# A change to a kernel

A Trainium2 kernel in raw Bass. Each change is traced through the code before it is run; then its result is given, and at the end why.

## The inputs

From the reference program:

~~~python
kernel_name = 'mk_conv_preact_d2_conv_nchw256_23fb9d'
~~~

The reference program's inputs, by name, type and shape:

~~~text
x: float32 [16, 256, 64, 64]
L0_conv_base_kernel: float32 [8, 32, 32, 3, 3]
L0_conv_ap_w1: float32 [64, 256]
L0_conv_ap_b1: float32 [64]
L0_conv_ap_w2: float32 [8, 64]
L0_conv_ap_b2: float32 [8]
L0_conv_meta_w1: float32 [64, 256]
L0_conv_meta_b1: float32 [64]
L0_conv_meta_w2: float32 [256, 64]
L0_conv_meta_b2: float32 [256]
L1_conv_Wq: float32 [256, 256]
L1_conv_bq: float32 [256]
L1_conv_Wkv: float32 [512, 256]
L1_conv_bkv: float32 [512]
L1_conv_Wproj: float32 [256, 256]
L1_conv_bproj: float32 [256]
L1_conv_dwc_w: float32 [32, 1, 5, 5]
L1_conv_dwc_b: float32 [32]
L1_conv_scale_param: float32 [1, 1, 256]
~~~

## The kernel

This version passes the check below. Parts that the changes do not touch are left out, as marked.

~~~python
import concourse.bass as bass
from concourse import mybir
from contextlib import ExitStack
def conv_then_focused_attention(
    nc: bass.Bass,
    xp: bass.AP,
    xr: bass.AP,
    conv_w: bass.AP,
    mlp_w1: bass.AP,
    mlp_b1: bass.AP,
    mlp_w2: bass.AP,
    mlp_b2: bass.AP,
    wqkv: bass.AP,
    bqkv: bass.AP,
    head_scale: bass.AP,
    wproj: bass.AP,
    bproj: bass.AP,
    bproj_patch: bass.AP,
    toeplitz: bass.AP,
    dw_taps: bass.AP,
    dw_b: bass.AP,
    mats: bass.AP,
    mask: bass.AP,
    out: bass.AP,
):
    f32, f16 = mybir.dt.float32, mybir.dt.float16
    ALU = mybir.AluOpType
    ACT = mybir.ActivationFunctionType
    AX = mybir.AxisListType
    RMAX = bass.bass_isa.ReduceOp.max
    B, C, N = out.shape[0], out.shape[1], out.shape[2] * out.shape[3]
    P = 128
    HALVES = C // P
    UNIT = 512
    NU = N // UNIT
    TPU = UNIT // P
    NT = N // P
    HD = 32
    HEADS = C // HD
    HPH = HEADS // HALVES
    TAPS = 9
    GROUPS = 8
    GPH = GROUPS // HALVES
    PW = 34
    PLANE = 33 * PW
    PIX = N // 4
    PAIRS = 2 * NU
    XS = 64.0
    GN_EPS = 1e-5
    FOCUS_EPS = 1e-6
    TINY = 1e-30
    KVC = P + HPH
    QUARTER_PI = 0.7853981633974483
    HALF_PI = 1.5707963267948966
    ctx = ExitStack()
    with ctx:
        def sb(name, shape, dt=f32):
            return ctx.enter_context(nc.sbuf_tensor(name, shape, dt))
        def pb(name):
            return ctx.enter_context(nc.psum_tensor(name, [P, 512], f32))
        def sem(name):
            return ctx.enter_context(nc.semaphore(name))
        x1 = nc.dram_tensor("x1", (B, C, 4, PIX), f32).ap()
        XHL = sb("XHL", [P, 2, HALVES, N], f16)
        V = sb("V", [P, HD, 2, NT * HEADS], f16)
        FM = V[:, :, :, :].rearrange("p c a n -> p (c a n)").bitcast(f32).rearrange("p (c n) -> p c n", c=HD)
        TP = sb("TP", [P, HD, 3, 2, P], f16)
        WQ = sb("WQ", [P, 2, HALVES, 3 * C], f16)
        BQ = sb("BQ", [P, 3 * C], f16)
        ONES = sb("ONES", [P, P], f16)
        WP = sb("WP", [P, 2, HALVES, C], f16)
        FL = sb("FL", [P, C])
        BD = sb("BD", [P, GPH, 2 * HALVES, 2, 4 * 2 * HD], f16)
        NOT = sb("NOT", [32, P + 2], f16)
        KB = sb("KB", [P, HALVES, TAPS, HD])
        ROT = sb("ROT", [P, HALVES, TAPS, HD])
        RHL = sb("RHL", [P, 2, 2, HALVES, 2, 3, 2 * HD], f16)
        RTMP = RHL[:, :, :, :, :, :, :].rearrange("p v a h s y n -> p (v a h s y n)").bitcast(f32)[
# ... lines 79 to 81 left out
        MATS = sb("MATS", [P, 3, P])
        ID, GM, SAME = (MATS[:, i, :] for i in range(3))
        MASK = sb("MASK", [P, GPH])
        KVS = sb("KVS", [P, HALVES, KVC])
        COEF = sb("COEF", [P, TAPS, HALVES * TAPS])
        WK = sb("WK", [P, 3 * PLANE])
        K2 = WK[:, 1024:2048].rearrange("p (a n) -> p a n", a=2)
        K3 = WK[:, 2048:3072].rearrange("p (a n) -> p a n", a=2)
        S = WK[:, :].bitcast(f16).rearrange("p (g a n) -> p g a n", g=3, a=2)
        SG = S.rearrange("p g a (r c) -> p g a r c", c=PW)
        VT = sb("VT", [P, 2, 2, HALVES, P + 2])
        QT = VT[:, :, :, :, :].rearrange("p a b c d -> p (a b c d)")[:, 0:1024].rearrange(
            "p (a h n) -> p a h n", a=2, h=HALVES)
        XP = sb("XP", [P, 3, PLANE])
        XG = XP[:, :, :].rearrange("p s (r c) -> p s r c", c=PW)
        U = XP[:, :, 0:2 * UNIT].rearrange("p s (h m y x) -> p s h m y x", h=HALVES, m=4, y=4)
        UF = XP[:, :, 0:2 * UNIT].rearrange("p s (h n) -> p s h n", h=HALVES)
        XR = sb("XR", [P, 4, PIX])
        O = XR[:, 0, :].rearrange("p (a n) -> p a n", a=2)
        OT = XR[:, 1, :].bitcast(f16).rearrange("p (a h n) -> p a h n", a=2, h=HALVES)
        R = XR[:, 2:4, :].rearrange("p s (h m n) -> p s h m n", h=HALVES, m=4)
        B1 = sb("B1", [P, 1])
        B2 = sb("B2", [P, 2, HALVES])
        BP = sb("BP", [P, HALVES])
        BPC = sb("BPC", [P, GROUPS])
        DWB = sb("DWB", [P, HD])
        CK = sb("CK", [P, 2])
        XX = sb("XX", [P, 2, HALVES, TAPS])
        XY = sb("XY", [P, 2, HALVES, TAPS])
        ST = sb("ST", [P, 2, GROUPS, 2, 6])
        MV = sb("MV", [P, 2, GROUPS, 2])
        GS = sb("GS", [P, 7, GROUPS])
        MEAN, DEV, SPREAD, VAR, ROOT, STD, RSTD = (GS[:, i, :] for i in range(7))
        SB = sb("SB", [P, 2, 3, GROUPS])
        PR0 = sb("PR0", [P, 2, GROUPS])
        POOLED = sb("POOLED", [P, HALVES])
        MODM = sb("MODM", [P, HALVES, GPH])
        MODC = sb("MODC", [P, GROUPS])
        PR = sb("PR", [P, 3, HALVES])
        SC1, BI1, BSC = (PR[:, i, :] for i in range(3))
        HID = sb("HID", [P, 3])
        ZB = sb("ZB", [P, 4, HALVES])
        SIN = sb("SIN", [P, 3, HALVES])
        TT = sb("TT", [P, 2, HALVES, TAPS])
        TU = sb("TU", [P, 2, HALVES, TAPS])
        TW = sb("TW", [P, 3, 2, HALVES * TAPS])
        S2 = sb("S2", [P, TPU])
        S6 = sb("S6", [P, TPU])
        RATIO = sb("RATIO", [P, 2, TPU])
        NORM = sb("NORM", [P, TPU])
        Z = sb("Z", [P, 2, HEADS])
        SCAL = sb("SCAL", [P, 24])
        def col(i):
            return SCAL[:, i:i + 1]
# ... lines 136 to 138 left out
        F = [pb("F0"), pb("F1")]
        VAB = ctx.enter_context(nc.psum_tensor("VAB", [P, 2, 512], f32))
        VA = [VAB[:, 0, :], VAB[:, 1, :]]
        T = [pb("T0"), pb("T1")]
        PP = pb("PP")
        DW = [F[0], F[1], VA[0], VA[1]]
        SM = pb("SM")
# ... lines 146 to 180 left out
        wr_rdy = sem("wr_rdy")
        cx_main, cx_rdy, ch_rdy, cl_rdy = sem("cx_main"), sem("cx_rdy"), sem("ch_rdy"), sem("cl_rdy")
        xn_rdy, h_rdy, l_rdy = sem("xn_rdy"), sem("h_rdy"), sem("l_rdy")
        conv_full, x1_rdy = sem("conv_full"), sem("x1_rdy")
# ... lines 185 to 196 left out
        VLO_CR, FM_CR, O_CR, OL_CR, Y_CR = 2, 4, 2, 2, 2
        AT_CR, OUT_CR, QT_CR = 1, 1, 1
        N_W = 15
        Y_OUT = 16 * HALVES
        X1_IN = 16 * 4
        N_CHAIN = (19, 23)
        N_ROT = 27
        N_WR = 14
        block = ctx.enter_context(nc.Block())
        VF = V[:, :, :, :].rearrange("p c a n -> p (c a n)").bitcast(f32)
# ... lines 207 to 211 left out
        W_A, W_B, W_C, W_D, W_E, W_F = (VF[:, 4096 + 256 * i:4352 + 256 * i] for i in range(6))
# ... lines 213 to 216 left out
        TS = XHL[:, :, :, :].rearrange("p a h n -> p (a h n)").bitcast(f32)[:, 0:CH2 * 3 * P]
        CHUNKS = CH2 * 3 * P // 512
        TPM = TP[:, :, :, :, :].rearrange("p c k a n -> p (c k) a n")
        def alive(u):
            return lambda d: 0 <= 2 * u + d < PAIRS
        def carry(eng):
            eng.sem_inc(carried, 1)
        IN_SLOT = (3, 3, 2)
        def planes_in(c, g):
            return 16 * (IN_SLOT[g % 3] * c + g // 3 + 1)
        def stats_in(c, g, first=False):
            return 16 * ((0 if first else 4 * c - 2) + g // 4 + 1)
        def residual_in(c, g, last=False):
            return 16 * (4 * c + (2 if last else 4) + g // 4 + 1)
# ... lines 231 to 251 left out
            def load_planes(c, g):
                sp.dma_start(XP[:, g % 3, :], xp[bass.ds(c, 1), g, :, :].rearrange("b p n -> (b p) n")
                             ).then_inc(xp_in[g % 3], 16)
            def load_pixels(c, g):
                sp.dma_start(XR[:, g % 4, :], xr[bass.ds(c, 1), g, :, :].rearrange("b p n -> (b p) n")
                             ).then_inc(xr_in[g % 4], 16)
            def load_unit(c, u):
                for h in range(HALVES):
                    sp.dma_start(UF[:, u % 3, h, :].rearrange("p (m n) -> p m n", m=4),
                                 x1u[bass.ds(c, 1), :, h, :, P * u:P * (u + 1)].rearrange("b p m n -> (b p) m n")
                                 ).then_inc(u_in[u % 3], 16)
            def load_residual(b, u):
                sp.wait_ge(y_out[u % 2], Y_OUT * (b * NU // 2 + u // 2 + OUT_CR))
                carry(sp)
                for h in range(HALVES):
                    sp.dma_start(R[:, u % 2, h, :, :],
                                 x1u[bass.ds(b, 1), :, h, :, P * u:P * (u + 1)].rearrange("b p m n -> (b p) m n")
                                 ).then_inc(r_in[u % 2], 16)
            def store_x1(c, g):
                sp.wait_ge(shifted, GROUPS * c + g + 1)
                carry(sp)
                for m in range(4):
                    sp.dma_start(x1[bass.ds(c, 1), HD * g:HD * (g + 1), m, :].rearrange("b c n -> (b c) n"),
                                 XR[HD * m:HD * (m + 1), g % 4, :]).then_inc(x1_out[g % 4], 16)
            def store(b, u):
                for h in range(HALVES):
                    sp.wait_ge(y_rdy, (b * NU + u) * HALVES + h + 1 + Y_CR)
                    carry(sp)
                    sp.dma_start(ov[bass.ds(b, 1), :, h, :, P * u:P * (u + 1)].rearrange("b p m n -> (b p) m n"),
                                 R[:, u % 2, h, :, :]).then_inc(y_out[u % 2], 16)
            def weights(c, first):
                sp.wait_ge(wr_rdy, N_WR * (c + 1))
                carry(sp)
                if not first:
                    sp.wait_ge(conv_full, 2 * GROUPS * c)
                    carry(sp)
                for j in range(GPH):
                    for p in range(4):
                        iy = 2 * HD * (1 - p // 2)
                        sp.dma_start(BD[32 * p:32 * p + 32, j, :, :, iy:iy + 6 * HD].rearrange(
                            "p a s n -> p (a s) n"), RHL[32 * j:32 * j + 32, p % 2].rearrange(
                            "p a h s y n -> p (a h s) (y n)")).then_inc(wt_in, 16)
# ... lines 294 to 308 left out
            def first_units(c):
                for s in range(4):
                    sp.wait_ge(x1_out[s], 2 * X1_IN * (c + 1))
                    carry(sp)
                sp.wait_ge(cl_rdy, GROUPS * (c + 1))
                carry(sp)
                for u in range(3):
                    load_unit(c, u)
            def next_unit(c, u):
                if u + 3 < NU:
                    sp.wait_ge(l_rdy, 2 * NU * c + HALVES * (u + 1))
                    carry(sp)
                    load_unit(c, u + 3)
            def first_planes(c):
                for g in range(3):
                    load_planes(c, g)
# ... lines 325 to 394 left out
            batch(B - 2, 1)
            batch(B - 1, 0)
            for s in range(2):
                sp.wait_ge(y_out[s], Y_OUT * (B * NU // 2 + OUT_CR))
                carry(sp)
        @block.gpsimd
        def _(pool):
            g_ = nc.gpsimd
            steps = [0]
            pool.wait_ge(set_dve, 1)
            g_.partition_all_reduce(SCAL[:, 0:4], S6[:, 0:4], P, RMAX).then_inc(set_pool, 1)
            pool.wait_ge(ready, 1)
            def link(c, ins):
                steps[0] += 1
                ins.then_inc(rot_chain, 1)
                pool.wait_ge(rot_chain, c * N_ROT + steps[0])
                carry(pool)
            def rotation(c):
                steps[0] = 0
                pool.wait_ge(trig_rdy, 3 * (c + 1))
                carry(pool)
                def of_angle(row):
                    return row.unsqueeze(3).broadcast_to([P, 2, HALVES, TAPS])
                cos = SIN[:, 1:2, :].broadcast_to([P, 2, HALVES])
                link(c, g_.tensor_tensor(TT[:, :, :, :], XX[:, :, :, :], of_angle(cos), ALU.mult))
                link(c, g_.tensor_tensor(TU[:, :, :, :], XY[:, :, :, :], of_angle(SIN[:, 0:3:2, :]), ALU.mult))
                link(c, g_.tensor_tensor(TT[:, :, :, :], TT[:, :, :, :], TU[:, :, :, :], ALU.add))
                tt = TT[:, :, :, :].rearrange("p k h t -> p k (h t)")
                link(c, g_.tensor_scalar(TW[:, 0], tt, -1.0, 0.0, ALU.mult, ALU.max))
                link(c, g_.tensor_scalar(TW[:, 2], tt, 0.0, None, ALU.max))
                link(c, g_.tensor_tensor(TW[:, 1], TW[:, 0], TW[:, 2], ALU.add))
                link(c, g_.tensor_scalar(TW[:, 1], TW[:, 1], -1.0, 1.0, ALU.mult, ALU.add))
                for jy in range(3):
                    wy = TW[:, jy, 1, :].unsqueeze(1).broadcast_to([P, 3, HALVES * TAPS])
                    link(c, g_.tensor_tensor(COEF[:, 3 * jy:3 * jy + 3, :], wy, TW[:, :, 0, :], ALU.mult))
                for j in range(TAPS):
                    cj = COEF[:, j, :].rearrange("p (h t) -> p h t", h=HALVES).unsqueeze(3).broadcast_to(
                        [P, HALVES, TAPS, HD])
                    kj = KB[:, :, j, :].unsqueeze(2).broadcast_to([P, HALVES, TAPS, HD])
                    dst = ROT if j == 0 else RTMP
                    link(c, g_.tensor_tensor(dst[:, :, :, :], cj, kj, ALU.mult))
                    if j:
                        link(c, g_.tensor_tensor(ROT[:, :, :, :], ROT[:, :, :, :], RTMP[:, :, :, :], ALU.add))
                assert steps[0] == N_ROT, steps
                rot = ROT[:, :, :, :].rearrange("p h (y x) o -> p h y x o", y=3)
                cells = RHL[:, :, :, :, :, :, :].rearrange("p v a h s y (x o) -> p v a h s y x o", x=2)
                g_.memset(cells[:, 0, :, :, 0, :, 0, :].rearrange("p a h y o -> p (a h) y o"), 0.0).then_inc(wr_rdy, 1)
                g_.memset(cells[:, 1, :, :, 1, :, 1, :].rearrange("p a h y o -> p (a h) y o"), 0.0).then_inc(wr_rdy, 1)
                for px in range(2):
                    for t in range(3):
                        s, x = divmod(t + 1 - px, 2)
                        g_.tensor_copy(cells[:, px, 0, :, s, :, x, :], rot[:, :, :, t, :]).then_inc(wr_rdy, 1)
                pool.wait_ge(wr_rdy, N_WR * c + 8)
                carry(pool)
                for px in range(2):
                    for t in range(3):
                        s, x = divmod(t + 1 - px, 2)
                        g_.tensor_tensor(cells[:, px, 1, :, s, :, x, :], rot[:, :, :, t, :],
                                         cells[:, px, 0, :, s, :, x, :], ALU.subtract).then_inc(wr_rdy, 1)
            def conv_inputs(c):
                for g in range(GROUPS):
                    pool.wait_ge(ch_rdy, GROUPS * c + g + 1)
                    carry(pool)
                    g_.tensor_tensor(S[:, g % 3, 1, :], XP[:, g % 3, :], S[:, g % 3, 0, :], ALU.subtract
                                     ).then_inc(cl_rdy, 1)
            def attn_input(c, u, h):
                pool.wait_ge(h_rdy, c * 2 * NU + HALVES * u + h + 1)
                carry(pool)
                at = slice(u * UNIT, (u + 1) * UNIT)
                lo, hi = (XHL[:, a, h, at].rearrange("p (y m x) -> p y m x", y=4, m=4) for a in (1, 0))
                g_.tensor_tensor(lo, U[:, u % 3, h].rearrange("p m y x -> p y m x"), hi, ALU.subtract
                                 ).then_inc(l_rdy, 1)
            def add_depthwise(b, u, p):
                m = b * PAIRS + 2 * u + p
                pool.wait_ge(z_rdy, 4 * m + 4)
                carry(pool)
                o = O[:, p, :].rearrange("p (t c e) -> p t c e", t=2, c=HD)
                fm = FM[:, :, bass.ds((u * TPU + 2 * p) * HEADS, 2 * HEADS)].rearrange("p c (t e) -> p t c e", t=2)
                g_.tensor_tensor(o, o, fm, ALU.add).then_inc(o_rdy, 2)
            def ones():
                g_.memset(VT[:, :, :, :, P:P + 1], 1.0).then_inc(ones_rdy, 1)
            def batch(b, last):
                if not last:
                    rotation(b + 1)
                    conv_inputs(b + 1)
                pool.wait_ge(fm_rdy, HD * (b + 1) + FM_CR)
                for u in range(1, NU + 1):
                    for p in range(2):
                        add_depthwise(b, u - 1, p)
                        if not last and u >= 3:
                            attn_input(b + 1, u - 3, p)
                if not last:
                    pool.wait_ge(attn_full, (b + 1) * NT + AT_CR)
                    carry(pool)
                    ones()
                    for u in (NU + 1, NU + 2):
                        for p in range(2):
                            attn_input(b + 1, u - 3, p)
            ones()
            rotation(0)
            conv_inputs(0)
            for u in range(NU):
                for h in range(HALVES):
                    attn_input(0, u, h)
            with pool.Fori(0, B - 1) as b:
                batch(b, False)
            batch(B - 1, True)
        @block.vector
        def _(dve):
            v = nc.vector
            steps = [0, 0, 0]
            def setup(ins):
                steps[2] += 1
                ins.then_inc(set_chain, 1)
                dve.wait_ge(set_chain, steps[2])
            for t in (ONES, BQ, KVS, BD, HID, NOT):
                setup(v.memset(t[:], XS if t is ONES else 0.0))
            setup(v.memset(CK[:, :], HALF_PI))
            for t in range(TAPS):
                for k in range(2):
                    value = float((t % 3, t // 3)[k] - 1)
                    setup(v.memset(XX[:, k, :, t:t + 1], value))
                    setup(v.memset(XY[:, 1 - k, :, t:t + 1], value))
            for s, n in ((x1_rdy, X1_CR), (f_max, MAX_CR), (f_cube, CUBE_CR), (v_lo, VLO_CR), (o_rdy, O_CR),
                         (ol_rdy, OL_CR), (cube_used, USED_CR),
# ... lines 520 to 560 left out
            def over(dst, src, top):
                setup(v.tensor_scalar(dst, src, TINY, None, ALU.max))
                setup(v.reciprocal(dst, dst))
                if top != 1.0:
                    setup(v.tensor_scalar(dst, dst, top, None, ALU.mult))
# ... lines 566 to 604 left out
            def link(c, layer, ins):
                steps[layer] += 1
                ins.then_inc(chain[layer], 1)
                dve.wait_ge(chain[layer], c * N_CHAIN[layer] + steps[layer])
            def deviations(c, layer):
                s_rdy = (s0_rdy, s1_rdy)[layer]
                dve.wait_ge(s_rdy, 2 * GROUPS * (c + 1))
                carry(dve)
                for g in range(GROUPS):
                    ins = v.bn_aggr(MV[:, layer, g, :], ST[:, layer, g, :, :].rearrange("p q s -> p (q s)"))
                    if g < GROUPS - 1:
                        steps[layer] += 1
                        ins.then_inc(chain[layer], 1)
                link(c, layer, ins)
                v.tensor_copy(DEV, MV[:, layer, :, 0]).then_inc(mean_rdy[layer], 1)
            def spreads(c, layer):
                dve.wait_ge(mean_mm[layer], c + 1)
                link(c, layer, v.tensor_copy(MEAN, SM[:, 0:8]))
                link(c, layer, v.tensor_tensor(DEV, DEV, MEAN, ALU.subtract))
                link(c, layer, v.tensor_tensor(SPREAD, DEV, DEV, ALU.mult))
                v.tensor_tensor(SPREAD, SPREAD, MV[:, layer, :, 1], ALU.add).then_inc(spread_rdy[layer], 1)
            def variance(c, layer):
                dve.wait_ge(spread_mm[layer], c + 1)
                v.tensor_scalar(VAR, SM[:, 8:16], GN_EPS, None, ALU.add).then_inc(var_rdy[layer], 1)
            def scale_and_bias(c, layer):
                dve.wait_ge(root_rdy[layer], c + 1)
                link(c, layer, v.reciprocal(STD, ROOT))
                link(c, layer, v.tensor_tensor(STD, STD, VAR, ALU.mult))
                link(c, layer, v.tensor_tensor(STD, STD, ROOT, ALU.add))
                link(c, layer, v.tensor_scalar(STD, STD, 0.5, None, ALU.mult))
                link(c, layer, v.reciprocal(RSTD, STD))
                sc, bi, dev = (SB[:, layer, i, :] for i in range(3))
                link(c, layer, v.tensor_scalar(sc, RSTD, XS, None, ALU.mult))
                link(c, layer, v.scalar_tensor_tensor(bi, MEAN, -1.0, sc, ALU.mult, ALU.mult))
                if layer == 0:
                    v.tensor_tensor(dev, DEV, RSTD, ALU.mult).then_inc(patch_rdy, 1)
                else:
                    for j in range(GPH):
                        r = slice(32 * j, 32 * j + 32)
                        ins = v.tensor_copy(PR[r, 0:2, :], SB[r, 1, 0:2, :].rearrange(
                            "p i (h g) -> p i h g", h=HALVES)[:, :, :, j])
                        if j < GPH - 1:
                            steps[1] += 1
                            ins.then_inc(chain[1], 1)
                    link(c, 1, ins)
                    link(c, 1, v.tensor_tensor(BSC, BP[:, :], SC1, ALU.mult))
                    v.tensor_tensor(BI1, BI1, BSC, ALU.subtract).then_inc(norm_rdy[1], 1)
            def channel_means(c):
                dve.wait_ge(patch_mm, c + 1)
                for j in range(GPH):
                    r = slice(32 * j, 32 * j + 32)
                    v.tensor_copy(POOLED[r, :], SM[r, 16 + j:24:GPH]).then_inc(pooled_rdy, 1)
            def hidden(c):
                dve.wait_ge(hid_mm, c + 1)
                link(c, 0, v.tensor_tensor(HID[:, 2:3], SM[:, 48:49], B1[:, :], ALU.add))
                for k in range(2):
                    r = slice(64 * k, 64 * k + 64)
                    v.tensor_scalar(HID[r, k:k + 1], HID[r, 2:3], 0.0, None, ALU.max).then_inc(hid_rdy, 1)
            def heads(c):
                dve.wait_ge(z_mm, c + 1)
                v.tensor_tensor(ZB[:, 0:2, :], SM[:, 52:56].rearrange("p (h k) -> p k h", k=2), B2[:, :, :],
                                ALU.add).then_inc(zb_rdy, 1)
            def modulation(c):
                dve.wait_ge(trig_rdy, 3 * (c + 1))
                v.scalar_tensor_tensor(MODM[:, :, :], ZB[:, 3, :].unsqueeze(2).broadcast_to([P, HALVES, GPH]), conv_fac,
                                       MASK[:, :].unsqueeze(1).broadcast_to([P, HALVES, GPH]), ALU.mult, ALU.mult
                                       ).then_inc(mod_rdy, 1)
            def modulation_back(c):
                dve.wait_ge(mod_mm, c + 1)
                v.tensor_copy(MODC[:, :], SM[:, 56:64]).then_inc(modc_rdy, 1)
            def take_norms(c):
                v.tensor_copy(PR0[:, :, :], SB[:, 0, 0:2, :]).then_inc(norm_rdy[0], 1)
            def pixel_stats(c, first=False):
                for g in range(GROUPS):
                    dve.wait_ge(xr_in[g % 4], stats_in(c, g, first))
                    carry(dve)
                    for q in range(2):
                        v.bn_stats(ST[:, 0, g, q, :], XR[:, g % 4, UNIT * q:UNIT * (q + 1)]).then_inc(s0_rdy, 1)
            def high(c, g):
                dve.wait_ge(cx_rdy, GROUPS * c + g + 1)
                if g >= 3:
                    dve.wait_ge(conv_full, 2 * (GROUPS * c + g - 3) + 2)
                v.tensor_copy(S[:, g % 3, 0, :], XP[:, g % 3, :]).then_inc(ch_rdy, 1)
            def conv_steps(c, first, last, stages):
                if not first:
                    dve.wait_ge(cube_used, (c - 1) * 2 * PAIRS + PAIRS + USED_CR)
                    dve.wait_ge(modc_rdy, c + 1)
                for g in range(3):
                    high(c, g)
                for g in range(GROUPS):
                    dve.wait_ge(xr_in[g % 4], residual_in(c, g, last))
                    for q in range(2):
                        n = 2 * (GROUPS * c + g) + q
                        dve.wait_ge(conv_full, n + 1)
                        if q == 1 and g + 3 < GROUPS:
                            high(c, g + 3)
                        tile = XR[:, g % 4, UNIT * q:UNIT * (q + 1)]
                        v.scalar_tensor_tensor(tile, VA[q], MODC[:, g:g + 1], tile, ALU.mult, ALU.add
                                               ).then_inc(x1_rdy, 1)
                        dve.wait_ge(x1_rdy, n + 1 + X1_CR)
                        v.bn_stats(ST[:, 1, g, q, :], tile).then_inc(s1_rdy, 1)
                    next(stages)()
            def attn_input(c, u, h, first):
                if not first:
                    dve.wait_ge(f_full, (c - 1) * 2 * PAIRS + PAIRS + 2 * (u + 1))
                dve.wait_ge(xn_rdy, c * 2 * NU + HALVES * u + h + 1)
                hi = XHL[:, 0, h, u * UNIT:(u + 1) * UNIT].rearrange("p (y m x) -> p y m x", y=4, m=4)
                v.tensor_copy(hi, U[:, u % 3, h].rearrange("p m y x -> p y m x")).then_inc(h_rdy, 1)
            def floor_max(n, p):
                dve.wait_ge(f_full, n + 1)
                fl = FL[:, :].unsqueeze(1).broadcast_to([P, 2, C])
                f = F[p][:, :].rearrange("p (t n) -> p t n", t=2)
                v.tensor_tensor(f, f, fl, ALU.max).then_inc(f_max, 1)
            def cube(n, p):
                dve.wait_ge(f_sq, 2 * (n + 1))
                dve.wait_ge(cube_used, n + 1)
                dve.wait_ge(f_six, 2 * n + 2)
                v.tensor_tensor(K3[:, p, :], K2[:, p, :], F[p][:, :], ALU.mult).then_inc(f_cube, 1)
            def ratio(n, p, a, b):
                cs = slice(2 * p, 2 * p + 2)
                dve.wait_ge(f_six, 2 * (n + 1) + SIX_CR)
                v.reciprocal(RATIO[:, 1, cs], b[:, cs]).then_inc(f_ratio, 1)
                dve.wait_ge(f_ratio, 2 * n + 1)
                for i in (2 * p, 2 * p + 1):
                    ins = v.tensor_scalar(RATIO[:, 0, i:i + 1], a[:, i:i + 1], RATIO[:, 1, i:i + 1], None, ALU.mult)
                ins.then_inc(f_ratio, 1)
            def scale_k(n, p):
                dve.wait_ge(f_root, n + 1)
                for t in range(2):
                    ks = K3[:, p, t * C:(t + 1) * C]
                    v.tensor_scalar(ks, ks, NORM[:, 2 * p + t:2 * p + t + 1], None, ALU.mult).then_inc(k_scaled, 1)
            def low_v(b, u, p):
                m = b * PAIRS + 2 * u + p
                dve.wait_ge(v_hi, m + 1)
                dve.wait_ge(v_true, m + 1)
                for t in range(2):
                    dst = bass.ds((u * TPU + 2 * p + t) * HEADS, HEADS)
                    ins = v.scalar_tensor_tensor(
                        V[:, :, 1, dst], VA[p][:, t * C:(t + 1) * C].rearrange("p (c h) -> p c h", c=HD), v_fac,
                        V[:, :, 0, dst], ALU.mult, ALU.subtract)
                ins.then_inc(v_lo, 1)
            def step_kv(b, u, p):
                n = b * 2 * PAIRS + 2 * u + p
                floor_max(n, p)
                ratio(n - 1, 1 - p, S2, S6)
                low_v(b, u - 1 + p, 1 - p)
                scale_k(n - 1, 1 - p)
                cube(n, p)
            def state(b):
                dve.wait_ge(state_full, b + 1)
                for h in range(HALVES):
                    o_v, o_d = (HPH, 0) if h == 0 else (0, P)
                    for q in range(HPH):
                        r = slice(32 * q, 32 * q + 32)
                        v.tensor_copy(KVS[r, h, o_v + q:o_v + P:HPH], T[h][r, q:P:HPH]).then_inc(state_rdy, 1)
                        v.tensor_copy(KVS[r, h, o_d + q:o_d + q + 1], T[h][r, P:P + 1]).then_inc(state_rdy, 1)
            zh = Z[:, :, :].rearrange("p t (h f) -> p t h f", h=HALVES)
            def denominators(b, u, p):
                m = b * PAIRS + 2 * u + p
                dve.wait_ge(attn_full, 2 * (m + 1) + AT_CR)
                dve.wait_ge(f_root, b * 2 * PAIRS + PAIRS + 2 * u + p + 1)
                av = VAB[:, :, :]
                den = bass.AP(av.tensor, av.offset, [list(av.ap[0]), [512, 2], [KVC + P, HALVES], [1, HPH]])
                eps = NORM[:, 2 * p:2 * p + 2].unsqueeze(2).unsqueeze(3).broadcast_to([P, 2, HALVES, HPH])
                v.tensor_tensor(zh, den, eps, ALU.add).then_inc(z_rdy, 1)
            def inverses(b, u, p):
                m = b * PAIRS + 2 * u + p
                dve.wait_ge(z_rdy, 4 * m + 1)
                v.reciprocal(Z[:, :, :], Z[:, :, :]).then_inc(z_rdy, 1)
            def quotients(b, u, p, first):
                m = b * PAIRS + 2 * u + p
                if first:
                    dve.wait_ge(x1_out[0], 2 * X1_IN * (b + 2))
                dve.wait_ge(z_rdy, 4 * m + 2)
                for t in range(2):
                    v.tensor_tensor(O[:, p, t * C:(t + 1) * C].rearrange("p (c h f) -> p h c f", c=HD, h=HALVES),
                                    VA[t][:, HPH:HPH + C].rearrange("p (h c f) -> p h c f", h=HALVES, c=HD),
                                    zh[:, t].unsqueeze(2).broadcast_to([P, HALVES, HD, HPH]), ALU.mult
                                    ).then_inc(z_rdy, 1)
            def finish(b, u, h):
                dve.wait_ge(y_full, (b * NU + u) * HALVES + h + 1)
                dve.wait_ge(r_in[u % 2], Y_OUT * (b * NU // 2 + u // 2 + 1))
                r = R[:, u % 2, h, :, :].rearrange("p m n -> p (m n)")
                v.scalar_tensor_tensor(r, (PP, SM)[h][:, :], out_fac, r, ALU.mult, ALU.add).then_inc(y_rdy, 1)
            def low_out(b, u, p):
                m = b * PAIRS + 2 * u + p
                dve.wait_ge(oh_rdy, m + 1)
                hi, lo = (OT[:, i, :, 2 * P * p:2 * P * (p + 1)] for i in range(2))
                v.scalar_tensor_tensor(lo, T[1][:, :].rearrange("p (h n) -> p h n", h=HALVES), a_o, hi, ALU.mult,
                                       ALU.subtract).then_inc(ol_rdy, 1)
# ... lines 795 to 818 left out
            def stages_0(c):
                yield lambda: spreads(c, 0)
                yield lambda: variance(c, 0)
                yield lambda: scale_and_bias(c, 0)
                yield lambda: channel_means(c)
                yield lambda: hidden(c)
                yield lambda: heads(c)
                yield lambda: None
                yield lambda: None
            def stages_1(c):
                yield lambda: spreads(c, 1)
                yield lambda: variance(c, 1)
                yield lambda: scale_and_bias(c, 1)
                yield lambda: None
                yield lambda: None
                yield lambda: None
            def idle():
                while True:
                    yield lambda: None
# ... lines 838 to 879 left out
            modulation_back(0)
            take_norms(0)
            assert steps[0] == N_CHAIN[0], steps
            pixel_stats(1)
            steps[0] = 0
            deviations(1, 0)
            conv_steps(0, True, False, stages_0(1))
            deviations(0, 1)
            take_norms(1)
            for stage in stages_1(0):
                stage()
            assert steps[0:2] == list(N_CHAIN), steps
            for u in range(NU):
                for h in range(HALVES):
                    attn_input(0, u, h, True)
            floor_max(0, 0)
            cube(0, 0)
            floor_max(1, 1)
            ratio(0, 0, S2, S6)
            scale_k(0, 0)
            cube(1, 1)
            with dve.Fori(0, B - 2) as b:
                batch(b, 2)
            batch(B - 2, 1)
            batch(B - 1, 0)
        @block.scalar
        def _(act):
            a = nc.scalar
            act.wait_ge(soft_rdy, 1)
            a.activation(W_C, W_A, ACT.Exp).then_inc(set_act, 1)
            act.wait_ge(soft_rdy, 2)
            a.activation(W_E, W_D, ACT.Ln).then_inc(set_act, 1)
            act.wait_ge(ready, 1)
            for s, n in ((f_six, SIX_CR), (fm_rdy, FM_CR)):
                act.sem_inc(s, n)
            for i in range(2 * CHUNKS):
                j = i % CHUNKS
                act.wait_ge(taps_in, 16 * (i // CHUNKS + 1))
                a.activation(TPM[:, 4 * i:4 * i + 4, 0, :], TS[:, 512 * j:512 * j + 512].rearrange(
                    "p (m n) -> p m n", m=4), ACT.Copy, scale=a_t).then_inc(tp_act, 1)
            def root(c, layer):
                act.wait_ge(var_rdy[layer], c + 1)
                a.activation(ROOT, VAR, ACT.Sqrt).then_inc(root_rdy[layer], 1)
            def squash(c):
                act.wait_ge(zb_rdy, c + 1)
                a.activation(ZB[:, 2, :], ZB[:, 0, :], ACT.Tanh).then_inc(squash_rdy, 1)
                a.activation(ZB[:, 3, :], ZB[:, 1, :], ACT.Sigmoid)
                act.wait_ge(squash_rdy, c + 1)
                a.activation(SIN[:, 0, :], ZB[:, 2, :], ACT.Sin, scale=QUARTER_PI).then_inc(trig_rdy, 1)
                a.activation(SIN[:, 1, :], ZB[:, 2, :], ACT.Sin, scale=QUARTER_PI, bias=CK[:, 0:1]
                             ).then_inc(trig_rdy, 1)
                a.activation(SIN[:, 2, :], ZB[:, 2, :], ACT.Sin, scale=-QUARTER_PI).then_inc(trig_rdy, 1)
            def planes(c, g):
                s = g % 3
                if g == 0:
                    act.wait_ge(norm_rdy[0], c + 1)
                act.wait_ge(xp_in[s], planes_in(c, g))
                a.activation(XP[:, s, :], XP[:, s, :], ACT.Identity, scale=PR0[:, 0, g:g + 1],
                             bias=PR0[:, 1, g:g + 1]).then_inc(cx_main, 1)
                act.wait_ge(cx_main, GROUPS * c + g + 1)
                for p in range(2):
                    edge = XG[64 * p:64 * p + 64, s, 32 * p, :]
                    a.activation(edge, edge, ACT.Copy, scale=0.0)
                for p in range(4):
                    edge = XG[32 * p:32 * p + 32, s, 1 - p // 2:33 - p // 2, 32 * (p % 2)]
                    ins = a.activation(edge, edge, ACT.Copy, scale=0.0)
                ins.then_inc(cx_rdy, 1)
            def attn_input(c, u, h):
                if h == 0:
                    act.wait_ge(u_in[u % 3], HALVES * planes_in(c, u))
                a.activation(UF[:, u % 3, h, :], UF[:, u % 3, h, :], ACT.Identity,
                             scale=SC1[:, h:h + 1], bias=BI1[:, h:h + 1]).then_inc(xn_rdy, 1)
            def squares(n, p):
                act.wait_ge(f_max, n + 1 + MAX_CR)
                act.wait_ge(f_cube, n + 1)
                act.wait_ge(f_six, 2 * n + 2)
                for t in range(2):
                    ts = slice(t * C, (t + 1) * C)
                    a.activation(K2[:, p, ts], F[p][:, ts], ACT.Square, scale=inv_a,
                                 accum_out=S2[:, 2 * p + t:2 * p + t + 1]).then_inc(f_sq, 1)
            def sixths(n, p):
                act.wait_ge(f_cube, n + 1 + CUBE_CR)
                for t in range(2):
                    a.activation(K2[:, p, t * C:(t + 1) * C], K3[:, p, t * C:(t + 1) * C], ACT.Square, scale=inv_a,
                                 accum_out=S6[:, 2 * p + t:2 * p + t + 1]).then_inc(f_six, 1)
            def norms(n, p, factor):
                cs = slice(2 * p, 2 * p + 2)
                act.wait_ge(f_ratio, 2 * (n + 1))
                a.activation(NORM[:, cs], RATIO[:, 0, cs], ACT.Sqrt, scale=factor).then_inc(f_root, 1)
            def copy_v(b, u, p):
                m = b * PAIRS + 2 * u + p
                act.wait_ge(v_full, m + 1)
                for t in range(2):
                    ins = a.activation(V[:, :, 0, bass.ds((u * TPU + 2 * p + t) * HEADS, HEADS)],
                                       VA[p][:, t * C:(t + 1) * C].rearrange("p (c h) -> p c h", c=HD),
                                       ACT.Copy, scale=v_fac)
                ins.then_inc(v_hi, 1)
                act.wait_ge(cube_used, b * 2 * PAIRS + 2 * u + p + 1)
                for t in range(2):
                    ins = a.activation(
                        VT[:, p, t, :, 0:P].rearrange("p h (c f) -> p h c f", c=HD),
                        VA[p][:, t * C:(t + 1) * C].rearrange("p (c h f) -> p h c f", c=HD, h=HALVES),
                        ACT.Copy, scale=inv_a)
                ins.then_inc(v_true, 1)
            def step_kv(b, u, p):
                n = b * 2 * PAIRS + 2 * u + p
                squares(n, p)
                norms(n - 1, 1 - p, inv_a2)
                copy_v(b, u, p)
                sixths(n, p)
            def depthwise(b, last):
                for c in range(HD):
                    act.wait_ge(dw_full, b * HD + c + 1)
                    a.activation(FM[:, c, :], DW[c % 4][:, 0:NT * HEADS], ACT.Identity, scale=fm_fac,
                                 bias=DWB[:, c:c + 1]).then_inc(fm_rdy, 1)
                    if not last and c in (20, 24, 28):
                        planes(b + 1, (c - 20) // 4)
            def transposed_q(b, u, p):
                act.wait_ge(cube_used, b * 2 * PAIRS + PAIRS + 2 * u + p + 1 + USED_CR)
                a.copy(QT[:, p, :, :], T[0][:, :].rearrange("p (h n) -> p h n", h=HALVES)).then_inc(qt_rdy, 1)
            def high_out(b, u, p):
                act.wait_ge(ot_full, b * PAIRS + 2 * u + p + 1)
                a.activation(OT[:, 0, :, 2 * P * p:2 * P * (p + 1)],
                             T[1][:, :].rearrange("p (h n) -> p h n", h=HALVES), ACT.Copy, scale=a_o
                             ).then_inc(oh_rdy, 1)
            def step_q(b, u, p, live, nxt, keys=False):
# ... lines 1006 to 1022 left out
            def shift(c, g):
                act.wait_ge(s1_rdy, 2 * (GROUPS * c + g) + 2)
                a.activation(XR[:, g % 4, :], XR[:, g % 4, :], ACT.Identity, bias=BPC[:, g:g + 1]
                             ).then_inc(shifted, 1)
            def conv_inputs(c, nxt):
                for g in range(3, GROUPS):
                    planes(c, g)
                    if g >= 4:
                        shift(c, g - 4)
                    if nxt and g == 5:
                        root(c + 1, 0)
                for g in range(4, GROUPS):
                    if nxt and g == 6:
                        squash(c + 1)
                    shift(c, g)
            def batch(b, ahead):
                last = ahead == 0
                for p in range(2):
                    copy_v(b, 0, p)
                with act.Fori(1, NU) as u:
                    for p in range(2):
                        step_kv(b, u, p)
                norms(b * 2 * PAIRS + PAIRS - 1, 1, inv_a2)
                depthwise(b, last)
                if not last:
                    conv_inputs(b + 1, ahead == 2)
                    act.wait_ge(x1_out[1], 2 * X1_IN * (b + 2))
                for u in range(3):
                    for p in range(2):
# ... lines 1052 to 1054 left out
                if not last:
                    act.wait_ge(norm_rdy[1], b + 2)
                for u in range(3, NU + 3):
                    for p in range(2):
# ... lines 1059 to 1064 left out
            root(0, 1)
            act.wait_ge(norm_rdy[1], 1)
            for u in range(NU):
                for h in range(HALVES):
# ... lines 1069 to 1073 left out
            sixths(1, 1)
            with act.Fori(0, B - 2) as b:
                batch(b, 2)
            batch(B - 2, 1)
            batch(B - 1, 0)
        @block.tensor
        def _(pe):
            t_ = nc.tensor
            def group_mean(c, layer):
                pe.wait_ge(mean_rdy[layer], c + 1)
                t_.matmul(SM[:, 0:8], GM, DEV, start=True, stop=True).then_inc(mean_mm[layer], 1)
            def group_spread(c, layer):
                pe.wait_ge(spread_rdy[layer], c + 1)
                t_.matmul(SM[:, 8:16], GM, SPREAD, start=True, stop=True).then_inc(spread_mm[layer], 1)
            def patch_mean(c):
                pe.wait_ge(patch_rdy, c + 1)
                t_.matmul(SM[:, 16:24], SAME, SB[:, 0, 2, :], start=True, stop=True).then_inc(patch_mm, 1)
            def hidden(c):
                pe.wait_ge(pooled_rdy, GPH * (c + 1))
                for h in range(HALVES):
                    ins = t_.matmul(SM[:, 48:49], W1[:, h, :], POOLED[:, h:h + 1], start=(h == 0), stop=(h == 1))
                ins.then_inc(hid_mm, 1)
            def heads(c):
                pe.wait_ge(hid_rdy, 2 * (c + 1))
                for h in range(HALVES):
                    o = 52 + 2 * h
                    ins = t_.matmul(SM[:, o:o + 2], W2[:, h * P:(h + 1) * P], HID[:, 0:2], start=True, stop=True)
                ins.then_inc(z_mm, 1)
            def modulation(c):
                pe.wait_ge(mod_rdy, c + 1)
                t_.matmul(SM[:, 56:64], SAME, MODM[:, :, :].rearrange("p h g -> p (h g)"), start=True, stop=True
                          ).then_inc(mod_mm, 1)
            PASSES = ((0, 0), (0, 1), (1, 0))
# ... lines 1107 to 1124 left out
            def small_0(c):
                of = {0: lambda: group_mean(c, 0), 1: lambda: group_spread(c, 0), 3: lambda: patch_mean(c),
                      4: lambda: hidden(c), 5: lambda: heads(c)}
                return lambda g: of.get(g, lambda: None)()
            def project(b, u, p, bank, c0):
                for t in range(2):
                    at = bass.ds(u * UNIT + (2 * p + t) * P, P)
                    o = bank[p][:, t * C:(t + 1) * C]
                    k = 0
                    for h, xa in ((0, 0), (1, 0), (0, 1), (1, 1)):
                        for wa in (0, 1) if xa == 0 else (0,):
                            t_.matmul(o, XHL[:, xa, h, at], WQ[:, wa, h, c0:c0 + C], start=(k == 0), stop=False)
                            k += 1
                    ins = t_.matmul(o, ONES[:, :], BQ[:, c0:c0 + C], start=False, stop=True)
                ins.then_inc(f_full if bank is F else v_full, 1)
            def accumulate_state(b, u, p):
                m = b * PAIRS + 2 * u + p
                pe.wait_ge(k_scaled, 2 * (m + 1))
                pe.wait_ge(v_true, m + 1)
                for t in range(2):
                    for h in range(HALVES):
                        ins = t_.matmul(T[h][:, 0:P + 1], K3[:, p, t * C + h * P:t * C + (h + 1) * P],
                                        VT[:, p, t, h, 0:P + 1], start=False, stop=False)
                ins.then_inc(cube_used, 1)
            def keys(b, u, p):
                pe.wait_ge(f_cube, b * 2 * PAIRS + 2 * u + p + 1)
                pe.wait_ge(h_rdy, b * 2 * NU + HALVES * (u + 1))
                pe.wait_ge(l_rdy, b * 2 * NU + HALVES * (u + 1))
                project(b, u, p, F, C)
            def values(b, u, p):
                pe.wait_ge(v_lo, b * PAIRS + 2 * u + p + 1)
                project(b, u, p, VA, 2 * C)
            def step_kv(b, u, p):
                keys(b, u, p)
                accumulate_state(b, u - 1, p)
                values(b, u, p)
# ... lines 1161 to 1173 left out
            def transpose_q(b, u, p):
                n = b * 2 * PAIRS + PAIRS + 2 * u + p
                pe.wait_ge(f_cube, n + 1 + CUBE_CR)
                pe.wait_ge(qt_rdy, b * PAIRS + 2 * u + p + QT_CR)
                for h in range(HALVES):
                    for t in range(2):
                        ins = t_.transpose(T[0][:, (2 * h + t) * P:(2 * h + t + 1) * P],
                                           K3[:, p, t * C + h * P:t * C + (h + 1) * P], ID)
                ins.then_inc(cube_used, 1)
            def attention(b, u, p):
                pe.wait_ge(qt_rdy, b * PAIRS + 2 * u + p + 1 + QT_CR)
                pe.wait_ge(o_rdy, 2 * (b * PAIRS + 2 * u + p) + O_CR)
                for t in range(2):
                    for h in range(HALVES):
                        ins = t_.matmul(VA[t][:, h * KVC:(h + 1) * KVC], QT[:, p, h, t * P:(t + 1) * P],
                                        KVS[:, h, :], start=True, stop=True)
                    ins.then_inc(attn_full, 1)
            def transpose_o(b, u, p):
                pe.wait_ge(o_rdy, b * NT + u * TPU + 2 * p + 2 + O_CR)
                pe.wait_ge(ol_rdy, b * PAIRS + 2 * u + p + OL_CR)
                for h in range(HALVES):
                    for t in range(2):
                        ins = t_.transpose(T[1][:, (2 * h + t) * P:(2 * h + t + 1) * P],
                                           O[:, p, t * C + h * P:t * C + (h + 1) * P], ID)
                ins.then_inc(ot_full, 1)
            def output(b, u, h):
                pe.wait_ge(ol_rdy, b * PAIRS + 2 * (u + 1) + OL_CR)
                pe.wait_ge(y_rdy, (b * NU + u) * HALVES + h + 1)
                k = 0
                for kk in range(HALVES):
                    for wa, xa in PASSES:
                        ins = t_.matmul((PP, SM)[h][:, :], WP[:, wa, kk, h * P:(h + 1) * P],
                                        OT[:, xa, kk, :].rearrange("p (y m x) -> p m y x", y=4, m=4),
                                        start=(k == 0), stop=(k == 5))
                        k += 1
                ins.then_inc(y_full, 1)
# ... lines 1210 to 1286 left out
def kernel(x, L0_conv_base_kernel, L0_conv_ap_w1, L0_conv_ap_b1, L0_conv_ap_w2, L0_conv_ap_b2, L0_conv_meta_w1,
# ... lines 1288 to 1293 left out
    B, C, H, W = x.shape
    G, HD = L0_conv_base_kernel.shape[0:2]
# ... lines 1296 to 1309 left out
    at, eye = np.arange(128), np.eye(128, dtype=np.float32)
    same_group = (at[:, None] % 32 // 8 == at[None, :] % 32 // 8).astype(np.float32) / 32
    same_channel = (at[:, None] % 32 == at[None, :] % 32).astype(np.float32) / 4
    arrays = {
# ... lines 1314 to 1327 left out
        "bproj_patch": np.tile(np.asarray(L1_conv_bproj).reshape(G, HD).T, (4, 1)),
# ... lines 1329 to 1336 left out
    args = [nc.dram_tensor(n, v.shape, mb.dt.from_np(v.dtype), kind="ExternalInput").ap() for n, v in arrays.items()]
    out = nc.dram_tensor("out", (B, C, 4, H * W // 4), mb.dt.float32, kind="ExternalOutput").ap()
# ... lines 1339 to 1343 left out
~~~

## The check

Each version is built for the chip and then run in the instruction-level simulator with its race detector on. The run must end, and the outputs must be finite and agree with the reference within bounds. A version can fail by a data race, a semaphore race, a deadlock, NaN or inf, wrong values, a read of memory that it has not written, or a refusal by the build. The simulator fills memory that was never written with NaN and refuses most reads of bytes that still belong to an earlier tile.

## Change 1, to the kernel above

~~~diff
--- before.py
+++ after.py
@@ -681,7 +681,13 @@
                     for q in range(2):
                         v.bn_stats(ST[:, 0, g, q, :], XR[:, g % 4, UNIT * q:UNIT * (q + 1)]).then_inc(s0_rdy, 1)
             def high(c, g):
-                dve.wait_ge(cx_rdy, GROUPS * c + g + 1)
+                dve.wait_ge(cx_main, GROUPS * c + g + 1)
+                s = g % 3
+                for p in range(2):
+                    v.memset(XG[64 * p:64 * p + 64, s, 32 * p, :], 0.0).then_inc(cx_rdy, 1)
+                for p in range(4):
+                    v.memset(XG[32 * p:32 * p + 32, s, 1 - p // 2:33 - p // 2, 32 * (p % 2)], 0.0).then_inc(cx_rdy, 1)
+                dve.wait_ge(cx_rdy, 6 * (GROUPS * c + g + 1))
                 if g >= 3:
                     dve.wait_ge(conv_full, 2 * (GROUPS * c + g - 3) + 2)
                 v.tensor_copy(S[:, g % 3, 0, :], XP[:, g % 3, :]).then_inc(ch_rdy, 1)
@@ -936,14 +942,6 @@
                 act.wait_ge(xp_in[s], planes_in(c, g))
                 a.activation(XP[:, s, :], XP[:, s, :], ACT.Identity, scale=PR0[:, 0, g:g + 1],
                              bias=PR0[:, 1, g:g + 1]).then_inc(cx_main, 1)
-                act.wait_ge(cx_main, GROUPS * c + g + 1)
-                for p in range(2):
-                    edge = XG[64 * p:64 * p + 64, s, 32 * p, :]
-                    a.activation(edge, edge, ACT.Copy, scale=0.0)
-                for p in range(4):
-                    edge = XG[32 * p:32 * p + 32, s, 1 - p // 2:33 - p // 2, 32 * (p % 2)]
-                    ins = a.activation(edge, edge, ACT.Copy, scale=0.0)
-                ins.then_inc(cx_rdy, 1)
             def attn_input(c, u, h):
                 if h == 0:
                     act.wait_ge(u_in[u % 3], HALVES * planes_in(c, u))
~~~

### Trace

1. The diff, hunk by hunk.
   - `high` on the Vector engine: the wait moves from `cx_rdy` to `cx_main`. Six memsets of edges of `XG` (a view of `XP`) are added, each raising `cx_rdy` by 1, then a wait for `6 * (GROUPS * c + g + 1)`.
   - `planes` on the Scalar engine: its own wait on `cx_main`, six edge activations and the `cx_rdy` increment go.

2. Operands. `XP` is SBUF float32, and `XG` views each plane as 33 rows of 34.
   - Row edges: p=0 gives partitions 0-63, row 0; p=1 gives partitions 64-127, row 32. Each has 34 elements.
   - Column edges: partitions start at 0, 32, 64 and 96. Rows are 1-32 for p=0,1 and 0-31 for p=2,3. Columns are 0,32,0,32.
   - All indices lie inside 33 by 34. The regions are those of the removed code, and set-up already uses Vector memsets with float constants.

3. Do the six memsets overlap, with no wait between them? p=0,1 columns begin at row 1, below row edge 0. p=2,3 columns end at row 31, above row edge 32. Column pieces have separate partitions. The six are disjoint, so no order among them is needed.

4. Are the memsets ordered after the normalisation in place? `a.activation(XP[:, s, :], XP[:, s, :], ACT.Identity, ...)` ends with `.then_inc(cx_main, 1)`. Plane (c=0, g=0) makes it 1, g=3 makes it 4, g=7 makes it 8; c=1, g=0 makes it 9. The new wait asks 1, 4, 8 and 9, so each value means that very plane has been written.

5. Is the following `v.tensor_copy(S[:, g % 3, 0, :], XP[:, g % 3, :])` a same-engine read after write? The Trainium skill's VectorE page warns that the per-instruction DRAIN does not make that safe without a semaphore. Here the memsets raise `cx_rdy` to 6 for g=0, 24 for g=3, 48 for g=7 and 54 for c=1, g=0; the wait asks 6, 24, 48, 54. The next call's six come after this wait in program order. The full count therefore cannot be met early, and all six have completed before the copy.

6. Another user of `cx_rdy` with the old scale? The printed Pool, PE and SP code waits on `ch_rdy`, `cl_rdy` and others, never `cx_rdy`. Parts of `batch` and `conv_loads` are left out, so a waiter there cannot be ruled out from the text; none is indicated. The only remaining printed increments are on the Vector engine.

7. Removed waits on ACT. `act.wait_ge(cx_main, ...)` served the edge activations, which read what Identity wrote. After its removal, the next `planes` uses another slot. The same slot returns at g+3 behind `xp_in[s]`. A reload requires the prior plane to have been consumed: Identity raises `cx_main`, the Vector copy raises `ch_rdy`, Pool waits and raises `cl_rdy`; `first_units` waits on `cl_rdy` for the `U` alias. The exact reload waits in `conv_loads` are left out, but the final consumer is still Pool's subtraction from `XP`, now behind copy and memsets alike.

8. May Pool or PE touch a plane while it is zeroed? Pool's subtraction waits `ch_rdy` at `GROUPS * c + g + 1`, raised by the copy after the memsets. PE takes S, which the memsets do not alter. S reuse remains guarded: for g=3 the copy waits `conv_full` at 2, for g=7 at 10 (c=0), still ahead of the copy.

9. Does moving the edges close a cycle? In `conv_steps`, `high` for 0,1,2 comes first; in step g with q=1, `high(c, g+3)` runs, up to g=4 giving plane 7. ACT reaches plane g+3 after at most `shift(c, g - 2)`, which needs `s1_rdy` from Vector step g-2, and, for planes 6 and 7 where `nxt` is set, `root(c + 1, 0)`, which needs `var_rdy[0]` from the stage of Vector step 1; both are already issued. For plane 7 the shift is `shift(c, 2)`, with Vector in step 4. ACT no longer waits on anything extra, and the `cx_rdy` wait depends only on already issued memsets. No cycle arises.

10. Values. The old edges were Copy with scale 0.0, the new ones are 0.0; for finite data the convolution and the `S` high and low halves agree. Counts grow by 48 per batch item, less than the 64 by which `z_rdy` grows with 16 pairs. No tile is added.

11. Weighing. The riskiest access is the copy reading `XP` just after the memsets, closed by `dve.wait_ge(cx_rdy, 6 * (GROUPS * c + g + 1))`; the write over the normalised plane is closed by the `cx_main` wait. What remains is an unseen waiter on `cx_rdy`, for which no printed line speaks. The forecast is a pass.

Verdict before the run: it passes the check (chance of passing: 90 in 100).

### Result

The version passed the check. It also gave the right result on a Trainium2 chip.

## Why change 1 passed

A near version failed with a data race:

~~~text
RaceCondition: Serialization hazard (Pool instruction with Q7 core 4 writing SBUF partitions 64-79 then Pool instruction with Q7 core 0 writing SBUF partitions 64-79): the earlier instruction is Pool instruction #49 and engine Pool is only synchronized with Pool instructions through #43 when the current instruction issues; two Q7 cores both reading, or both writing, the same 16 SBUF partitions at the same time can corrupt data and hang the Pool engine (seen on trn2 hardware). Make the Pool engine wait for the earlier instruction's completion before it issues the current one.
Earlier instruction:
[cut]
~~~

From that version to this one:

~~~diff
--- before.py
+++ after.py
@@ -452,16 +452,5 @@
                         g_.tensor_tensor(cells[:, px, 1, :, s, :, x, :], rot[:, :, :, t, :],
                                          cells[:, px, 0, :, s, :, x, :], ALU.subtract).then_inc(wr_rdy, 1)
-            def edges(c, g):
-                s = g % 3
-                pool.wait_ge(cx_main, GROUPS * c + g + 1)
-                carry(pool)
-                for p in range(2):
-                    g_.memset(XG[64 * p:64 * p + 64, s, 32 * p, :], 0.0)
-                for p in range(4):
-                    ins = g_.memset(XG[32 * p:32 * p + 32, s, 1 - p // 2:33 - p // 2, 32 * (p % 2)], 0.0)
-                ins.then_inc(cx_rdy, 1)
             def conv_inputs(c):
-                for g in range(3):
-                    edges(c, g)
                 for g in range(GROUPS):
                     pool.wait_ge(ch_rdy, GROUPS * c + g + 1)
@@ -469,6 +458,4 @@
                     g_.tensor_tensor(S[:, g % 3, 1, :], XP[:, g % 3, :], S[:, g % 3, 0, :], ALU.subtract
                                      ).then_inc(cl_rdy, 1)
-                    if g + 3 < GROUPS:
-                        edges(c, g + 3)
             def attn_input(c, u, h):
                 pool.wait_ge(h_rdy, c * 2 * NU + HALVES * u + h + 1)
@@ -695,5 +682,11 @@
                         v.bn_stats(ST[:, 0, g, q, :], XR[:, g % 4, UNIT * q:UNIT * (q + 1)]).then_inc(s0_rdy, 1)
             def high(c, g):
-                dve.wait_ge(cx_rdy, GROUPS * c + g + 1)
+                dve.wait_ge(cx_main, GROUPS * c + g + 1)
+                s = g % 3
+                for p in range(2):
+                    v.memset(XG[64 * p:64 * p + 64, s, 32 * p, :], 0.0).then_inc(cx_rdy, 1)
+                for p in range(4):
+                    v.memset(XG[32 * p:32 * p + 32, s, 1 - p // 2:33 - p // 2, 32 * (p % 2)], 0.0).then_inc(cx_rdy, 1)
+                dve.wait_ge(cx_rdy, 6 * (GROUPS * c + g + 1))
                 if g >= 3:
                     dve.wait_ge(conv_full, 2 * (GROUPS * c + g - 3) + 2)
~~~

The edge zeroing could most easily break in two places. The first is the copy of `XP` into `S` straight after the memsets on the same engine. Six memsets raise `cx_rdy` by 1 each, and `dve.wait_ge(cx_rdy, 6 * (GROUPS * c + g + 1))` holds the copy until all six have completed; the VectorE page says the engine's DRAIN alone does not make such a read safe.

The second is the engine. The near version zeroed the edges in `edges`, with `g_.memset` on 64- and 32-partition slices. By the settled core map, the slice `64 * p:64 * p + 64` with p=1 gives partitions 64-79 to core 0. A full-width instruction starting at partition 0 gives them to core 4.

The message names exactly those cores. Pool is synchronised through #43, and #49 is six later. That matches the six unwaited `ALU.subtract` instructions after the wait for `N_WR * c + 8`. The pair is therefore likely the last of these and the p=1 row memset. The wait on `cx_main` orders Scalar before Pool, not Pool before Pool.

With `v.memset` in `high`, the printed per-batch Pool instructions all start at partition 0, so each core keeps its own partitions. The rule comes from the message.

The trace in hindsight. The forecast was right. Step 5 decided it: the counts 6, 24, 48 and 54 recount correctly, and all six increments belong to the plane about to be copied. Step 4 closes the write over the normalised plane, and step 9's order (plane 7 after `shift(c, 2)`, Vector in step 4) also recounts. Step 7 rested partly on reload waits in lines left out of the print, and step 6 on there being no waiter on `cx_rdy` in left-out lines. The simulator run raised no race or deadlock from either, and the chip run gave the right result. The trace did not examine the Q7 core map, which this version's Vector memsets do not engage.

To carry over. When small partition-slice writes move to another engine, count the increments they make against the reader's wait. If Pool is the target, also check that neighbouring unwaited Pool instructions with other start partitions do not give the same 16 partitions to different cores.
